# A change to a kernel

A Trainium2 kernel in raw Bass for eight cores. Each change is traced through the code before it is run; then its result is given, and at the end why.

## The inputs

From the reference program:

~~~python
kernel_name = 'mk_seq_preln_d1_jaxref_1024_b41d9e'
def setup_inputs(seed: int = 0):
    np.random.seed(seed)
    _w = jnp.asarray
    def _L0_attn_setup():
        import jax, jax.numpy as jnp
        import numpy as np
        BLOCK = 1024
        def _block_cumsum_flat(x):
            shape = x.shape
            flat = x.reshape(-1, BLOCK)
            y = jnp.cumsum(flat, axis=-1)
            return y.reshape(shape)
        key = jax.random.key(seed)
        k1, k2, k3 = jax.random.split(key, 3)
        b, s, h = (8, 4096, 1024)
        x = jax.random.normal(k1, (b, s, h), dtype=jnp.float32)
        bound = 1.0 / np.sqrt(h)
        W = jax.random.uniform(k2, (h, h), dtype=jnp.float32, minval=-bound, maxval=bound)
        bias = jax.random.uniform(k3, (h,), dtype=jnp.float32, minval=-bound, maxval=bound)
        return {'x': x, 'W': W, 'bias': bias}
    _L0_attn_in = _L0_attn_setup()
    def _L0_ffn_setup():
        import jax, jax.numpy as jnp
        import numpy as np
        D_IN, D_HID = (1024, 4096)
        def _ternary(key, shape):
            return jax.random.randint(key, shape, -1, 2).astype(jnp.float32)
        def _tlin(x, w, s):
            return jnp.einsum('bsi,oi->bso', x, w) * s
        key = jax.random.key(seed)
        ks = jax.random.split(key, 12)
        inv = lambda fan: 1.0 / np.sqrt(fan).astype(np.float32)
        return {'x': jax.random.normal(ks[0], (4, 2048, D_IN), dtype=jnp.float32), 'w1_w': _ternary(ks[1], (D_HID, D_IN)), 'w1_s': jax.random.uniform(ks[2], (D_HID,), dtype=jnp.float32) * inv(D_IN), 'w2_w': _ternary(ks[3], (D_HID, D_IN)), 'w2_s': jax.random.uniform(ks[4], (D_HID,), dtype=jnp.float32) * inv(D_IN), 'h1_w': _ternary(ks[5], (D_HID, D_HID)), 'h1_s': jax.random.uniform(ks[6], (D_HID,), dtype=jnp.float32) * inv(D_HID), 'h2_w': _ternary(ks[7], (D_HID, D_HID)), 'h2_s': jax.random.uniform(ks[8], (D_HID,), dtype=jnp.float32) * inv(D_HID), 'w3_w': _ternary(ks[9], (D_IN, D_HID)), 'w3_s': jax.random.uniform(ks[10], (D_IN,), dtype=jnp.float32) * inv(D_HID)}
    _L0_ffn_in = _L0_ffn_setup()
    _d = {
        "L0_attn_x": _L0_attn_in["x"],
        "L0_attn_W": _L0_attn_in["W"],
        "L0_attn_bias": _L0_attn_in["bias"],
        "L0_ffn_w1_w": _L0_ffn_in["w1_w"],
        "L0_ffn_w1_s": _L0_ffn_in["w1_s"],
        "L0_ffn_w2_w": _L0_ffn_in["w2_w"],
        "L0_ffn_w2_s": _L0_ffn_in["w2_s"],
        "L0_ffn_h1_w": _L0_ffn_in["h1_w"],
        "L0_ffn_h1_s": _L0_ffn_in["h1_s"],
        "L0_ffn_h2_w": _L0_ffn_in["h2_w"],
        "L0_ffn_h2_s": _L0_ffn_in["h2_s"],
        "L0_ffn_w3_w": _L0_ffn_in["w3_w"],
        "L0_ffn_w3_s": _L0_ffn_in["w3_s"],
    }
    _x0 = _d["L0_attn_x"]
    _d["L0_attn_x"] = jax.random.normal(jax.random.fold_in(jax.random.key(seed), 1), (8, 2048, 1024), dtype=_x0.dtype)
    del _x0
    return _d
~~~

## The kernel

This version passes the check below. Parts that the changes do not touch are left out, as marked.

~~~python
import numpy as np
import ml_dtypes
import concourse.bass as bass
import concourse.mybir as mybir
from contextlib import ExitStack
from concourse.bass_utils import run_bass_kernel_spmd
BF16NP = ml_dtypes.bfloat16
F32 = mybir.dt.float32
BF16 = mybir.dt.bfloat16
AF = mybir.ActivationFunctionType
ALU = mybir.AluOpType
ADD, SUB, MUL = ALU.add, ALU.subtract, ALU.mult
P = 128
C = 1024
HT = 512
NCH = 2
TPC = NCH * C
ND = 8
INV_D = 1.0 / 1024.0
EPS = 1e-5
ORDER = (1, 6, 5, 2, 7, 3, 4)
OPENS = {1: 1, 2: 1, 6: 6, 7: 6, 4: 6, 5: 5, 3: 5}
ORDER_FIRST = (1, 3, 2, 6, 5, 7, 4)
OPENS_FIRST = {1: 1, 2: 1, 6: 6, 7: 6, 4: 6, 5: 3, 3: 3}
SECOND_BANK = (5, 4)
NU = 52
NQ = 44
def first(n):
    return n % NU in (16, 32, 48)
def order_of(n):
    return ORDER_FIRST if first(n) else ORDER
def opener(n, p):
    return (OPENS_FIRST if first(n) else OPENS)[p]
def layer_of(i):
    return "w12" if i < 16 else "h1" if i < 32 else "h2" if i < 48 else "w3"
def group_of(n):
    c, i = divmod(n, NU)
    return NQ * c + (i // 2 if i < 16 else i - 8)
def last_unit(q):
    c, g = divmod(q, NQ)
    return NU * c + (2 * g + 1 if g < 8 else g + 8)
def doubled(n):
    c, i = divmod(n, NU)
    return (NU + 16) * c + (2 * (i + 1) if i < 16 else 16 + i + 1)
def pairs_upto(n):
    c, i = divmod(n, NU)
    return 16 * c + min(i + 1, 16)
def hidden_upto(n):
    c, i = divmod(n, NU)
    return 32 * c + max(0, min(i + 1, 48) - 16)
def outs_upto(n):
    c, i = divmod(n, NU)
    return 4 * c + max(0, i + 1 - 48)
def plain_upto(n):
    return n + 1 - outs_upto(n)
PLACES = {}
# ... lines 57 to 65 left out
NORM_PARTS = {3: (0, 1), 4: (1, 3), 5: (3, 4), 6: (4, 6), 8: (6, 8)}
SPILL_PARTS = ((0, 8), (8, 15))
H23_PARTS = {3: (8, 15, 16), 2: (8, 16), 1: (16,)}
T_NO = {}
# ... lines 70 to 76 left out
NEXT = {"w12": "h1", "h1": "h2", "h2": "w3"}
RHS = {1: "B11", 2: "B21", 3: "B22", 4: "T4", 5: "T1", 6: "T2", 7: "T3"}
def tensor_order():
    def norm(k, c):
        return [("LN", k, c, 0), ("LN", k, c, 1)]
    out = [("BIAS",), ("LN", 1, 0, 0)] + [("HH", 0, m) for m in range(4)] + [("LN", 1, 0, 1)]
    out += [("HH", 1, m) for m in range(3)] + norm(1, 1) + [("HH", 1, 3), ("H", 1, 0), ("H", 1, 1)] + norm(2, 0)
    out += [("H", 1, o) for o in range(2, 8)]
    for n in range(NCH * NU):
        out += [("P", n, p) for p in order_of(n)]
        if n == 1:
            out += norm(2, 1)
    return out
PE_AT = {k: i + 1 for i, k in enumerate(tensor_order())}
CHAINS = [k for k in tensor_order() if k[0] != "P" or opener(k[1], k[2]) == k[2]]
CHAIN_AT = {k: i for i, k in enumerate(CHAINS)}
def build_nc():
    nc = bass.Bass("TRN2", target_bir_lowering=False)
    def din(name, shape, dt=F32):
        return nc.dram_tensor(name, shape, dt, kind="ExternalInput").ap()
# ... lines 97 to 109 left out
    outT = nc.dram_tensor("outT", [1024, TPC], F32, kind="ExternalOutput").ap()
    x1d = nc.dram_tensor("x1d", [1024, TPC], F32, kind="Internal").ap()
    xnd = nc.dram_tensor("xnd", [P, 8192], BF16, kind="Internal").ap()
    sp12 = nc.dram_tensor("sp12", [P, 8192], BF16, kind="Internal").ap()
    sp22 = nc.dram_tensor("sp22", [P, 8192], BF16, kind="Internal").ap()
    with ExitStack() as stack:
        ec = stack.enter_context
        def sb(name, n, dt):
            return ec(nc.sbuf_tensor(name, [P, n], dt))
        def sem(name):
            return ec(nc.semaphore(name))
        sl = [sb("sl%d" % i, 8192, BF16) for i in range(9)]
        raw = [sb("raw%d" % i, 8192, BF16) for i in range(2)]
        sums = sb("sums", 3 * 2048, BF16)
        tmp = sb("tmp", 4096, F32)
        x_more = sb("x_more", HT, F32)
        ones_sb = sb("ones_sb", P, BF16)
        s1_sb = sb("s1_sb", 32, F32)
        s2_sb = sb("s2_sb", 32, F32)
        sh1_sb = sb("sh1_sb", 32, F32)
        sh2_sb = sb("sh2_sb", 32, F32)
        s3_sb = sb("s3_sb", 8, F32)
        bias_sb = sb("bias_sb", 8, F32)
        cst = sb("cst", 3, F32)
        ps = [ec(nc.psum_tensor("ps%d" % i, [P, C], F32)) for i in range(4)]
        s_const, s_brow = sem("s_const"), sem("s_brow")
        s_wl = [sem("s_wl%d" % i) for i in range(ND)]
        s_x0l = [[sem("s_x0l%d_%d" % (h, i)) for i in range(ND)] for h in range(2)]
        s_x1l = [sem("s_x1l%d" % i) for i in range(ND)]
        s_x1 = [sem("s_x1_%d" % c) for c in range(NCH)]
        s_xnst, s_xnld = sem("s_xnst"), sem("s_xnld")
        s_w = [[sem("s_w%d_%d" % (i, b)) for b in range(4)] for i in range(2)]
        s_st12 = [sem("s_st12_%d" % i) for i in range(2)]
        s_st22 = [sem("s_st22_%d" % i) for i in range(2)]
        s_b12 = [sem("s_b12_%d" % i) for i in range(2)]
        s_b22 = [sem("s_b22_%d" % i) for i in range(2)]
        s_rx = [[sem("s_rx%d_%d" % (t, i)) for i in range(4)] for t in range(2)]
        s_out = [sem("s_out%d" % i) for i in range(4)]
        s_pe = sem("s_pe")
        v_set, v_bsum, v_wcum, v_bias = sem("v_set"), sem("v_bsum"), sem("v_wcum"), sem("v_bias")
        v_xbf, v_var, v_xc, v_xn = sem("v_xbf"), sem("v_var"), sem("v_xc"), sem("v_xn")
        v_t, v_xh, v_x1 = sem("v_t"), sem("v_xh"), sem("v_x1")
        v_S = {k: sem("v_S%d" % k) for k in (1, 2, 3, 4)}
        v_T = {k: sem("v_T%d" % k) for k in (1, 2, 3, 4)}
        v_X = {k: sem("v_X%d" % k) for k in (1, 2, 3, 4)}
        v_uD = sem("v_uD")
        v_u2, v_q, v_c22, v_c12, v_c21 = sem("v_u2"), sem("v_q"), sem("v_c22"), sem("v_c12"), sem("v_c21")
        v_r12, v_r21, v_r22 = sem("v_r12"), sem("v_r21"), sem("v_r22")
        e_c11 = sem("e_c11")
        a_xbf, a_sq, a_cast, a_mbf, a_msq = sem("a_xbf"), sem("a_sq"), sem("a_cast"), sem("a_mbf"), sem("a_msq")
        a_ln, a_exp = sem("a_ln"), sem("a_exp")
        a_s1, a_s1s, a_g0, a_s22 = sem("a_s1"), sem("a_s1s"), sem("a_g0"), sem("a_s22")
        a_c22, a_c12, a_c21 = sem("a_c22"), sem("a_c12"), sem("a_c21")
        g_xc, g_u0, g_u1 = sem("g_xc"), sem("g_u0"), sem("g_u1")
        block = ec(nc.Block())
        def f32(t, lo, n):
            return t[:, lo // 2: lo // 2 + 2 * n].bitcast(F32)
        def x_t(c, i):
            return f32(sl[2 * c + i // 4], 4096 * (i % 4), C)
        def w_raw(i):
            return f32(sl[4 + i // 4], 4096 * (i % 4), C)
        def w_cum(i):
            return sl[6][:, i * C:(i + 1) * C]
        def xbf(c, i):
            return sl[7 + c][:, i * C:(i + 1) * C]
        def xb2(c, i):
            return sl[4 + c][:, i * C:(i + 1) * C]
        def sq(k, c, i):
            t = {(1, 0): raw[1], (1, 1): raw[0], (2, 0): raw[1], (2, 1): sl[0]}[k, c]
            return t[:, i * C:(i + 1) * C]
        def half(ap, h):
            return ap[:, h * HT:(h + 1) * HT]
        def msq(k, c, h):
            return f32(sl[8], 8192 + 2048 * h, HT) if (k, c) == (2, 1) else tmp[:, 2048 + 512 * h: 2560 + 512 * h]
        def var(k, c, h):
            if (k, c) == (2, 1):
                return f32(sl[8], 12288 + 2048 * h, HT)
            lo = C * (k == 1 and c == 1) + HT * h
            return tmp[:, lo:lo + HT]
        def root1(c):
            return tmp[:, C * c: C * c + C]
# ... lines 191 to 195 left out
        def blk(q, b):
            return raw[q % 2][:, b * 2048:(b + 1) * 2048]
        def ssum(k):
            return sums[:, {1: 0, 2: 1, 4: 2}[k] * 2048: {1: 0, 2: 1, 4: 2}[k] * 2048 + 2048]
        def lhs(q, p):
            if p in (1, 2, 4, 7):
                return blk(q, {1: 0, 2: 1, 7: 2, 4: 3}[p])
            return ssum({5: 1, 6: 2, 3: 4}[p])
        def x_blk(c, i, h, k0=0, k1=4):
            t = sl[PLACES[c, "h1"]["X"]]
            return t[:, (4 * i + k0) * C: (4 * i + k1) * C].rearrange("p (k t) -> p k t", t=C)[:, :, h * HT:(h + 1) * HT]
        def x_sum(c, k):
            t = sl[PLACES[c, "h1"]["XT"]]
            j = {2: 0, 3: 1, 4: 2}[k]
            return t[:, j * 2048:(j + 1) * 2048]
        def x_sum3(c, k):
            return x_sum(c, k).rearrange("p (k t) -> p k t", t=HT)
        def rhs_first(c, p, k):
            if p in (1, 2, 3, 5):
                i, h = {1: (0, 0), 2: (1, 0), 3: (1, 1), 5: (0, 1)}[p]
                return sl[PLACES[c, "h1"]["X"]][:, (4 * i + k) * C + h * HT: (4 * i + k) * C + (h + 1) * HT]
            return x_sum(c, {6: 2, 7: 3, 4: 4}[p])[:, k * HT:(k + 1) * HT]
        def opnd(c, layer, name, k0, k1=None):
            t = sl[PLACES[c, layer][name]]
            return t[:, k0 * HT:(k0 + 1 if k1 is None else k1) * HT]
        def big(c, j):
            return f32(sl[PLACES[c, "h1"]["T4"]], 4096 * j, C)
        def gate0_f(c):
            return big(c, 1)
        def s1_big(c):
            return big(c, 0)
        def u2_big(c):
            return big(c, 2)
        def q_big(c):
            return big(c, 3)
# ... lines 231 to 233 left out
        def stage12(k):
            return tmp[:, 256 * (k % 2): 256 * (k % 2) + 256].bitcast(BF16)
        def stage22(k):
            return tmp[:, 512 + 256 * (k % 2): 512 + 256 * (k % 2) + 256].bitcast(BF16)
        q_h, s1_h, u2_h = tmp[:, 1024:1536], tmp[:, 3072:3584], tmp[:, 3584:4096]
        def x_blocks(c, j):
            if j % 2 == 0:
                return [tmp[:, 512 * b: 512 * b + 512] for b in range(4)]
            t = sl[PLACES[c, "w3"]["free"][1]]
            return [x_more[:, :], tmp[:, 2560:3072], f32(t, 12288, HT), f32(t, 14336, HT)]
        s1_o, u2_o, q_o = tmp[:, 2048:2560], tmp[:, 3072:3584], tmp[:, 3584:4096]
        def bank(key):
            return ps[CHAIN_AT[key] % 4]
        def bank_of(n, p):
            return bank(("P", n, opener(n, p)))
        def one_bank(n, p):
            return half(bank_of(n, p), 1 if first(n) and p in SECOND_BANK else 0)
        def read_out(key):
            if key[0] == "BIAS":
# ... lines 253 to 267 left out
        def xbf_done(c, h, i):
            return (v_xbf, 8 + i + 1) if c else (a_xbf, i + 1) if h else (v_xbf, i + 1)
        def sq_no(k, c, h, i):
            return 8 * h + i + 1 if (k, c) == (1, 0) else 8 + 8 * (2 * (k - 1) + c) + i + 1
        def xc_no(k, c, i):
            return 8 * (2 * (k - 1) + c) + i + 1
        def ln_no(k, c, h):
            return 2 * {(1, 0): 0, (1, 1): 1, (2, 0): 2, (2, 1): 3}[k, c] + h + 1
        @block.sync
        def _(e):
            e.dma_start(out=brow, in_=biasr).then_inc(s_brow, 16)
            def load_half(h):
                for i in range(ND):
                    e.dma_start(out=half(x_t(0, i), h), in_=xT[i * P:(i + 1) * P, h * HT:(h + 1) * HT]
                                ).then_inc(s_x0l[h][i], 16)
# ... lines 283 to 288 left out
            for c in range(NCH):
                for i in range(ND):
                    e.wait_ge(v_x1, ND * c + i + 1)
                    e.dma_start(out=x1d[i * P:(i + 1) * P, c * C:(c + 1) * C], in_=x_t(c, i)).then_inc(s_x1[c], 16)
            e.wait_ge(v_xn, 16)
            e.dma_start(out=xnd, in_=sl[5][:, :]).then_inc(s_xnst, 16)
            def spill(n, k):
# ... lines 296 to 311 left out
                for t in range(2):
                    e.wait_ge(s_st22[t], 16 * ((done + 1 - t) // 2))
                e.wait_ge(s_pe, PE_AT["P", n, 6])
                for t, (k0, k1) in enumerate(SPILL_PARTS):
                    e.dma_start(out=opnd(c, nxt, "B22", k0, k1), in_=sp22[:, k0 * HT:k1 * HT]).then_inc(s_b22[t], 16)
            k = 0
            for c in range(NCH):
                for i in range(16, 48):
                    n = NU * c + i
                    spill(n, k)
                    k += i % 16 < 15
                    if i == 31:
                        for t in range(2):
                            e.wait_ge(s_b12[t], 16 * (2 * c + 1))
                            e.wait_ge(s_b22[t], 16 * (2 * c + 1))
                    if i == 47 and c == 0:
                        for t in range(2):
                            e.wait_ge(s_b12[t], 32)
                            e.wait_ge(s_b22[t], 32)
                def load_residual(j):
                    for b, (t, oh, h) in enumerate(zip(x_blocks(c, j), (0, 0, 1, 1), (0, 1, 0, 1))):
                        o = 4 * oh + j
                        e.dma_start(out=t, in_=x1d[o * P:(o + 1) * P, c * C + h * HT: c * C + (h + 1) * HT]
                                    ).then_inc(s_rx[j % 2][b], 16)
                for j in range(4):
                    n = NU * c + 48 + j
                    if j == 0:
                        e.wait_ge(a_c22, hidden_upto(n))
                        for c2 in range(c + 1):
                            e.wait_ge(s_x1[c2], 128)
                        for t2 in range(2):
                            e.wait_ge(s_st12[t2], 16 * 15 * (c + 1))
                            e.wait_ge(s_st22[t2], 16 * 15 * (c + 1))
                        load_residual(0)
                        e.wait_ge(s_pe, PE_AT["P", n - 1, 4])
                        load_residual(1)
                    elif j < 3:
                        for b in range(4):
                            e.wait_ge(s_out[b], 16 * (4 * c + j))
                        load_residual(j + 1)
                        if c == 0 and j == 1:
                            e.wait_ge(s_xnst, 16)
                            e.dma_start(out=sl[PLACES[1, "h1"]["X"]][:, :], in_=xnd).then_inc(s_xnld, 16)
                    x11, x12, x21, x22 = x_blocks(c, j)
                    for b, t, oh, h, ready, cnt in ((0, x11, 0, 0, e_c11, doubled(n)), (3, x22, 1, 1, v_c22, n + 1),
                                                    (1, x12, 0, 1, v_c12, n + 1), (2, x21, 1, 0, v_c21, n + 1)):
                        o = 4 * oh + j
                        e.wait_ge(ready, cnt)
                        e.dma_start(out=outT[o * P:(o + 1) * P, c * C + h * HT: c * C + (h + 1) * HT], in_=t
                                    ).then_inc(s_out[b], 16)
            for b in range(4):
                e.wait_ge(s_out[b], 16 * 8)
        @block.gpsimd
        def _(e):
            def load(q, b):
                c, g = divmod(q, NQ)
                src, r = (w12, g) if g < 8 else (h1w, g - 8) if g < 24 else (h2w, g - 24) if g < 40 else (w3w, g - 40)
                r = 4 * r + b
                e.dma_start(out=blk(q, b), in_=src[r * P:(r + 1) * P, :]).then_inc(s_w[q % 2][b], 16)
            def refill(q):
                if q + 2 >= NCH * NQ:
                    return
                n = last_unit(q)
                e.wait_ge(s_pe, PE_AT["P", n, 7])
                load(q + 2, 2)
                load(q + 2, 0)
                e.wait_ge(s_pe, PE_AT["P", n, 3])
                load(q + 2, 1)
                e.wait_ge(s_pe, PE_AT["P", n, 4])
                load(q + 2, 3)
            for i in range(ND):
                e.wait_ge(a_mbf, ln_no(1, 0, 0))
                e.tensor_tensor(half(xbf(0, i), 0), half(xbf(0, i), 0), half(mbf, 0), SUB).then_inc(g_xc, 1)
            e.wait_ge(s_pe, PE_AT["LN", 1, 1, 1])
            for b in (2, 3, 0, 1):
                load(0, b)
            e.wait_ge(s_pe, PE_AT["LN", 2, 0, 1])
            for b in (2, 3, 0, 1):
                load(1, b)
            for c in range(NCH):
                for p in range(16):
                    n = NU * c + p
                    if n == 0:
                        e.wait_ge(s_x1[0], 128)
                        e.wait_ge(s_x1[1], 128)
                    q = NQ * c + p // 2
                    if p % 2 == 1:
                        e.wait_ge(s_pe, PE_AT["P", n, 7])
                        load(q + 2, 2)
                        load(q + 2, 0)
                        e.wait_ge(s_pe, PE_AT["P", n, 3])
                        load(q + 2, 1)
                    e.wait_ge(v_c22, n + 1)
                    e.wait_ge(a_c12, hidden_upto(n) + 2 * pairs_upto(n))
                    for h, name in enumerate(("B12", "B22")):
                        e.tensor_tensor(opnd(c, "h1", name, p), half(gate1, h), half(c22_big, h), MUL).then_inc(g_u1, 1)
                    if p % 2 == 1:
                        e.wait_ge(s_pe, PE_AT["P", n, 4])
                        load(q + 2, 3)
                    e.wait_ge(v_c21, n + 1)
                    for h, name in enumerate(("B11", "B21")):
                        e.tensor_tensor(opnd(c, "h1", name, p), half(gate0, h), half(c21_big, h), MUL).then_inc(g_u0, 1)
                for i in range(16, NU):
                    refill(group_of(NU * c + i))
        @block.tensor
        def _(e):
            def wait_banks(key):
                if CHAIN_AT[key] >= 4:
                    e.wait_ge(*read_out(CHAINS[CHAIN_AT[key] - 4]))
            def bias_columns():
                e.wait_ge(v_bsum, 1)
                for t in range(ND):
                    m = e.matmul(bank(("BIAS",))[:, t:t + 1], bsum[:, t * P:(t + 1) * P], cst[0:1, 2:3], start=True, stop=True)
                m.then_inc(s_pe, 1)
# ... lines 426 to 440 left out
            def attn_tile(h, o, i):
                return e.matmul(half(bank(("HH", h, o // 2)), o % 2), w_cum(i)[:, o * P:(o + 1) * P], half(xbf(0, i), h),
                                start=(i == 0), stop=(i == ND - 1), skip_group_check=True)
            def attn_first():
                for i in range(ND):
                    e.wait_ge(v_wcum, i + 1)
                    e.wait_ge(g_xc, i + 1)
                    for o in range(ND):
                        if i == 0 and o % 2 == 0:
                            wait_banks(("HH", 0, o // 2))
                        m = attn_tile(0, o, i)
                        if i == ND - 1 and o % 2 == 1:
                            m.then_inc(s_pe, 1)
            def attn_second(j):
                wait_banks(("HH", 1, j))
                for i in range(ND):
                    if j == 0:
                        e.wait_ge(v_xc, xc_no(1, 0, i))
                    for o in (2 * j, 2 * j + 1):
                        m = attn_tile(1, o, i)
                m.then_inc(s_pe, 1)
            def attn(o):
                wait_banks(("H", 1, o))
                for i in range(ND):
                    if o == 0:
                        e.wait_ge(v_xc, xc_no(1, 1, i))
                    for h in range(2):
                        m = e.matmul(half(bank(("H", 1, o)), h), w_cum(i)[:, o * P:(o + 1) * P], half(xbf(1, i), h),
                                     start=(i == 0), stop=(i == ND - 1))
                m.then_inc(s_pe, 1)
            def weights_ready(n, p):
                q = group_of(n)
                if p in (1, 2, 4):
                    e.wait_ge(s_w[q % 2][{1: 0, 2: 1, 4: 3}[p]], 16 * (q // 2 + 1))
                else:
                    e.wait_ge(v_S[{5: 1, 6: 2, 7: 3, 3: 4}[p]], q + 1)
            def chain_ready(n, p):
                if p == opener(n, p):
                    wait_banks(("P", n, p))
                elif first(n) and p in SECOND_BANK:
                    pass
                elif p == 2:
                    e.wait_ge(a_s1, plain_upto(n))
                    if layer_of(n % NU) == "w3":
                        e.wait_ge(a_s1s, outs_upto(n))
                elif p == 7:
                    e.wait_ge(v_u2, n + 1)
                elif p == 3:
                    e.wait_ge(v_q, n + 1)
                else:
                    e.wait_ge(v_c22, n + 1)
            def first_layer(c, pr):
                n = NU * c + pr
                q = group_of(n)
                for p in ORDER:
                    weights_ready(n, p)
                    chain_ready(n, p)
                    if pr == 0 and p in (1, 2, 3):
                        if c == 0:
                            e.wait_ge(v_xn, ND)
                        else:
                            e.wait_ge(s_xnld, 16)
                    elif pr == 0:
                        e.wait_ge(v_X[{5: 1, 6: 2, 7: 3, 4: 4}[p]], c + 1)
                    for h in range(2):
                        for k in range(4):
                            j = ((2 * (pr % 2) + h) * 4 + k) * P
                            m = e.matmul(half(bank_of(n, p), h), lhs(q, p)[:, j:j + P], rhs_first(c, p, k),
                                         start=(p == opener(n, p) and k == 0), stop=(k == 3), skip_group_check=True)
                    m.then_inc(s_pe, 1)
            def operand_ready(n, p, k):
                c, i = divmod(n, NU)
                l = (i - 16) // 16
                if p == 4:
                    if k in (0, 8):
                        e.wait_ge(v_T[4], T_NO[4, c, l, k + 8])
                elif l == 0:
                    if k in (0, 15):
                        if p in (1, 2, 3):
                            e.wait_ge(g_u1 if p == 3 else g_u0, 2 * (16 * c + max(k + 1, 15)))
                        else:
                            t = {5: 1, 6: 2, 7: 3}[p]
                            e.wait_ge(v_T[t], T_NO[t, c, 0, max(k + 1, 15)])
                elif p == 1:
                    if k == 0:
                        e.wait_ge(e_c11, doubled(n - 1))
                elif p == 2:
                    if k in (0, 15):
                        e.wait_ge(a_c21, 32 * c + 16 * l - (k == 0))
                elif p == 3:
                    if k in (0, 8):
                        e.wait_ge(s_b22[k // 8], 16 * (2 * c + l))
                    if k == 15:
                        e.wait_ge(a_c22, 32 * c + 16 * l)
                elif p == 6:
                    if k in (0, 8):
                        e.wait_ge(v_T[2], T_NO[2, c, l, k + 8])
                elif k == 0:
                    t = {5: 1, 7: 3}[p]
                    e.wait_ge(v_T[t], T_NO[t, c, l, 16])
            def product(n, p, ks):
                c, i = divmod(n, NU)
                for k in ks:
                    if first(n):
                        operand_ready(n, p, k)
                    opens = p == opener(n, p) or (first(n) and p in SECOND_BANK)
                    m = e.matmul(one_bank(n, p), lhs(group_of(n), p)[:, k * P:(k + 1) * P],
                                 opnd(c, layer_of(i), RHS[p], k),
                                 start=(opens and k == 0), stop=(k == 15), skip_group_check=True)
                return m
            def unit(n):
# ... lines 552 to 579 left out
            for c in range(NCH):
                for pr in range(16):
                    first_layer(c, pr)
                    if c == 0 and pr == 1:
                        norm(2, 1, 0)
                        norm(2, 1, 1)
# ... lines 586 to 588 left out
        def _(e):
            def variance(k, c, h):
                e.wait_ge(a_msq, ln_no(k, c, h))
                e.scalar_tensor_tensor(var(k, c, h), half(bank(("LN", k, c, h)), 1), INV_D, msq(k, c, h), MUL, SUB
                                       ).then_inc(v_var, 1)
            def cast(c, i):
                if c == 0:
                    e.wait_ge(s_x0l[0][i], 16)
                    e.tensor_copy(half(xbf(0, i), 0), half(x_t(0, i), 0)).then_inc(v_xbf, 1)
                else:
                    e.wait_ge(s_x1l[i], 16)
                    e.tensor_copy(xbf(1, i), x_t(1, i)).then_inc(v_xbf, 1)
            def center_second(i):
                e.wait_ge(a_mbf, ln_no(1, 0, 1))
                e.tensor_sub(half(xbf(0, i), 1), half(xbf(0, i), 1), half(mbf, 1)).then_inc(v_xc, 1)
            def center(k, c, i):
                t = xbf(c, i) if k == 1 else xb2(c, i)
                e.wait_ge(a_mbf, ln_no(k, c, 1))
                e.tensor_sub(t, t, mbf).then_inc(v_xc, 1)
            def scaled(c, i):
                e.wait_ge(a_exp, ln_no(2, c, 1))
                e.wait_ge(v_xc, xc_no(2, c, i))
                e.tensor_mul(xb2(c, i), xb2(c, i), rbf[c]).then_inc(v_xn, 1)
            def residual_half(o, h):
                b, x = half(bank(("HH", h, o // 2)), o % 2), half(x_t(0, o), h)
                e.wait_ge(s_pe, PE_AT["HH", h, o // 2])
                if o == 0:
                    e.wait_ge(a_exp, ln_no(1, 0, h))
                    e.wait_ge(a_sq, sq_no(1, 0, h, ND - 1))
                    e.wait_ge(*xbf_done(0, h, ND - 1))
                e.tensor_tensor(b, b, half(root1(0), h), MUL).then_inc(v_t, 1)
                e.wait_ge(v_t, ND * h + o + 1)
                e.scalar_tensor_tensor(x, b, bias_sb[:, o:o + 1], x, ADD, ADD).then_inc(v_x1 if h else v_xh, 1)
            def residual(o):
                h = bank(("H", 1, o))
                e.wait_ge(s_pe, PE_AT["H", 1, o])
                if o == 0:
                    e.wait_ge(a_exp, ln_no(1, 1, 1))
                    e.wait_ge(a_sq, sq_no(1, 1, 1, ND - 1))
                    e.wait_ge(*xbf_done(1, 1, ND - 1))
                e.tensor_tensor(h[:, :], h[:, :], root1(1), MUL).then_inc(v_t, 1)
                e.wait_ge(v_t, 2 * ND + o + 1)
                e.scalar_tensor_tensor(x_t(1, o), h[:, :], bias_sb[:, o:o + 1], x_t(1, o), ADD, ADD).then_inc(v_x1, 1)
            def weight_sum(q, k):
                w = s_w[q % 2]
                n = last_unit(q - 1) if q else None
                if k == 1:
                    if q:
                        e.wait_ge(s_pe, PE_AT["P", n, 5])
                    e.wait_ge(w[2], 16 * (q // 2 + 1))
                    e.wait_ge(w[3], 16 * (q // 2 + 1))
                    e.tensor_tensor(ssum(1), blk(q, 2), blk(q, 3), ADD).then_inc(v_S[1], 1)
                elif k == 2:
                    if q:
                        e.wait_ge(s_pe, PE_AT["P", n, 6])
                    e.wait_ge(w[0], 16 * (q // 2 + 1))
                    e.wait_ge(v_S[1], q + 1)
                    e.tensor_tensor(ssum(2), ssum(1), blk(q, 0), SUB).then_inc(v_S[2], 1)
                elif k == 3:
                    e.wait_ge(v_S[1], q + 1)
                    e.wait_ge(w[0], 16 * (q // 2 + 1))
                    e.tensor_tensor(blk(q, 2), blk(q, 0), blk(q, 2), SUB).then_inc(v_S[3], 1)
                else:
                    if q:
                        e.wait_ge(s_pe, PE_AT["P", n, 3])
                    e.wait_ge(w[1], 16 * (q // 2 + 1))
                    e.wait_ge(v_S[2], q + 1)
                    e.tensor_tensor(ssum(4), blk(q, 1), ssum(2), SUB).then_inc(v_S[4], 1)
            def x_sums(c):
                if c == 0:
                    e.wait_ge(v_xn, 8)
                else:
                    e.wait_ge(s_xnld, 16)
                e.tensor_tensor(x_sum3(c, 3), x_blk(c, 1, 1), x_blk(c, 0, 1), SUB).then_inc(v_X[3], 1)
                e.wait_ge(v_X[3], c + 1)
                e.tensor_tensor(x_sum3(c, 2), x_sum3(c, 3), x_blk(c, 0, 0), ADD).then_inc(v_X[2], 1)
                e.tensor_tensor(x_blk(c, 0, 1), x_blk(c, 0, 1), x_blk(c, 0, 0), SUB).then_inc(v_X[1], 1)
                e.wait_ge(v_X[2], c + 1)
                e.tensor_tensor(x_sum3(c, 4), x_blk(c, 1, 0), x_sum3(c, 2), SUB).then_inc(v_X[4], 1)
            def t3(c, layer, k0, k1):
                e.tensor_tensor(opnd(c, layer, "T3", k0, k1), opnd(c, layer, "B22", k0, k1),
                                opnd(c, layer, "B12", k0, k1), SUB).then_inc(v_T[3], 1)
            def t2(c, layer, k0, k1, no):
                e.wait_ge(v_T[3], no)
                e.tensor_tensor(opnd(c, layer, "T2", k0, k1), opnd(c, layer, "T3", k0, k1),
                                opnd(c, layer, "B11", k0, k1), ADD).then_inc(v_T[2], 1)
            def t1(c, layer, k0, k1):
                e.tensor_tensor(opnd(c, layer, "T1", k0, k1), opnd(c, layer, "B12", k0, k1),
                                opnd(c, layer, "B11", k0, k1), SUB).then_inc(v_T[1], 1)
            def t4(c, l):
                layer = ("h1", "h2", "w3")[l]
                for k0, k1 in ((0, 8), (8, 16)):
                    e.tensor_tensor(opnd(c, layer, "T4", k0, k1), opnd(c, layer, "B21", k0, k1),
                                    opnd(c, layer, "T2", k0, k1), SUB).then_inc(v_T[4], 1)
            def first_layer(c, pr):
                n = NU * c + pr
                A, B, D = bank_of(n, 1), bank_of(n, 6), bank_of(n, 5)
                e.wait_ge(s_pe, PE_AT["P", n, 6])
                e.wait_ge(a_s1, plain_upto(n))
                if n:
                    e.wait_ge(a_c12, hidden_upto(n - 1) + 2 * pairs_upto(n - 1))
                e.tensor_tensor(u2_big(c), B[:, :], s1_big(c), ADD).then_inc(v_u2, 1)
                if pr == 0:
                    weight_sum(group_of(n), 3)
                e.wait_ge(s_pe, PE_AT["P", n, 5])
                e.tensor_tensor(q_big(c), D[:, :], s1_big(c), ADD).then_inc(v_q, 1)
                if pr % 2 == 0:
                    weight_sum(group_of(n), 4)
                else:
                    weight_sum(group_of(n) + 1, 1)
                e.wait_ge(s_pe, PE_AT["P", n, 7])
                e.wait_ge(v_q, n + 1)
                if n:
                    e.wait_ge(g_u1, 2 * pairs_upto(n - 1))
                if pr == 0 and c:
                    for b in range(4):
                        e.wait_ge(s_out[b], 64)
                e.tensor_tensor(c22_big, B[:, :], q_big(c), ADD).then_inc(v_c22, 1)
                if pr % 2:
                    weight_sum(group_of(n) + 1, 2)
                e.wait_ge(s_pe, PE_AT["P", n, 3])
                e.wait_ge(v_u2, n + 1)
                e.tensor_tensor(u2_big(c), D[:, :], u2_big(c), ADD).then_inc(v_c12, 1)
                e.wait_ge(s_pe, PE_AT["P", n, 4])
                if n:
                    e.wait_ge(g_u0, 2 * pairs_upto(n - 1))
                e.tensor_tensor(c21_big, B[:, :], s1_big(c), ADD).then_inc(v_c21, 1)
                if pr == 15:
                    weight_sum(group_of(n) + 1, 4)
                if pr % 2:
                    weight_sum(group_of(n) + 1, 3)
                for part in H1_PARTS.get(pr, []):
                    hidden_sums(c, *part)
                if pr == 15:
                    for part in H1_PARTS[16]:
                        hidden_sums(c, *part)
            def hidden_sums(c, t, k0, k1):
                e.wait_ge(g_u1, 2 * (16 * c + k1))
                e.wait_ge(g_u0, 2 * (16 * c + k1))
                if t == 3:
                    if k0 == 0 and c == 0:
                        e.wait_ge(s_xnst, 16)
                        e.wait_ge(s_pe, PE_AT["LN", 2, 1, 1])
                    t3(c, "h1", k0, k1)
                elif t == 2:
                    t2(c, "h1", k0, k1, T_NO[3, c, 0, k1])
                else:
                    e.wait_ge(v_T[2], T_NO[2, c, 0, k1])
                    t1(c, "h1", k0, k1)
            def hidden(n):
                c, i = divmod(n, NU)
                B, D = one_bank(n, 6), one_bank(n, 5)
# ... lines 741 to 814 left out
                e.wait_ge(v_c22, n + 1)
                e.tensor_tensor(s1_h, B2, s1_h, ADD).then_inc(v_c21, 1)
            def outputs(n):
                c, i = divmod(n, NU)
                j = i - 48
                A, B, D = (one_bank(n, p) for p in (1, 6, 5))
                x11, x12, x21, x22 = x_blocks(c, j)
                sa, sb_ = s3_sb[:, j:j + 1], s3_sb[:, 4 + j:5 + j]
                w = 16 * (2 * c + j // 2 + 1)
                q = group_of(n)
                e.wait_ge(s_pe, PE_AT["P", n, 6])
                e.wait_ge(a_s1s, outs_upto(n))
                e.wait_ge(v_c12, n)
                e.tensor_tensor(u2_o, B, s1_o, ADD).then_inc(v_u2, 1)
                weight_sum(q, 3)
                weight_sum(q, 4)
                e.wait_ge(s_pe, PE_AT["P", n, 5])
                e.wait_ge(v_c22, n)
                e.tensor_tensor(q_o, D, s1_o, ADD).then_inc(v_q, 1)
                e.wait_ge(s_pe, PE_AT["P", n, 2])
                e.wait_ge(s_rx[j % 2][0], w)
                e.scalar_tensor_tensor(x11, A, sa, x11, MUL, ADD).then_inc(e_c11, 1)
                e.wait_ge(s_rx[j % 2][3], w)
                e.wait_ge(v_q, n + 1)
                e.scalar_tensor_tensor(x22, q_o, sb_, x22, MUL, ADD).then_inc(v_r22, 1)
                e.wait_ge(s_rx[j % 2][1], w)
                e.wait_ge(v_u2, n + 1)
                e.scalar_tensor_tensor(x12, u2_o, sa, x12, MUL, ADD).then_inc(v_r12, 1)
                e.wait_ge(s_rx[j % 2][2], w)
                e.scalar_tensor_tensor(x21, s1_o, sb_, x21, MUL, ADD).then_inc(v_r21, 1)
                e.wait_ge(s_pe, PE_AT["P", n, 7])
                e.wait_ge(v_r22, outs_upto(n))
                e.scalar_tensor_tensor(x22, B, sb_, x22, MUL, ADD).then_inc(v_c22, 1)
                e.wait_ge(s_pe, PE_AT["P", n, 3])
                e.wait_ge(v_r12, outs_upto(n))
                e.scalar_tensor_tensor(x12, D, sa, x12, MUL, ADD).then_inc(v_c12, 1)
                if q + 1 < NCH * NQ:
                    weight_sum(q + 1, 1)
                    weight_sum(q + 1, 2)
                e.wait_ge(s_pe, PE_AT["P", n, 4])
                e.wait_ge(v_r21, outs_upto(n))
                e.scalar_tensor_tensor(x21, B, sb_, x21, MUL, ADD).then_inc(v_c21, 1)
                if c == 0 and j == 2:
                    x_sums(1)
            def outputs_first(n):
                c, i = divmod(n, NU)
                A, B, B2, D, D2 = (one_bank(n, p) for p in (1, 6, 4, 3, 5))
                x11, x12, x21, x22 = x_blocks(c, 0)
                sa, sb_ = s3_sb[:, 0:1], s3_sb[:, 4:5]
                w = 16 * (2 * c + 1)
                q = group_of(n)
                e.wait_ge(s_pe, PE_AT["P", n, 6])
                e.wait_ge(a_s1s, outs_upto(n))
                e.wait_ge(a_c12, hidden_upto(n) + 2 * pairs_upto(n))
                e.tensor_tensor(u2_o, B, s1_o, ADD).then_inc(v_u2, 1)
                e.wait_ge(s_rx[0][1], w)
                e.scalar_tensor_tensor(x12, D, sa, x12, MUL, ADD).then_inc(v_uD, 1)
                e.wait_ge(a_c21, hidden_upto(n))
                e.wait_ge(v_T[2], T_NO[2, c, 2, 16])
                t4(c, 2)
                e.wait_ge(s_rx[0][0], w)
                e.scalar_tensor_tensor(x11, A, sa, x11, MUL, ADD).then_inc(e_c11, 1)
                e.wait_ge(v_u2, n + 1)
                e.wait_ge(v_uD, 3 * (c + 1))
                e.scalar_tensor_tensor(x12, u2_o, sa, x12, MUL, ADD).then_inc(v_r12, 1)
                e.wait_ge(s_pe, PE_AT["P", n, 5])
                e.wait_ge(v_r12, outs_upto(n))
                e.scalar_tensor_tensor(x12, D2, sa, x12, MUL, ADD).then_inc(v_c12, 1)
                e.wait_ge(s_rx[0][3], w)
                e.scalar_tensor_tensor(x22, D2, sb_, x22, MUL, ADD).then_inc(v_r22, 1)
                e.wait_ge(s_pe, PE_AT["P", n, 7])
                e.tensor_tensor(q_o, B, s1_o, ADD).then_inc(v_q, 1)
                e.wait_ge(v_q, n + 1)
                e.wait_ge(v_r22, outs_upto(n))
                e.scalar_tensor_tensor(x22, q_o, sb_, x22, MUL, ADD).then_inc(v_c22, 1)
                e.wait_ge(s_rx[0][2], w)
                e.scalar_tensor_tensor(x21, q_o, sb_, x21, MUL, ADD).then_inc(v_r21, 1)
                weight_sum(q + 1, 1)
                weight_sum(q + 1, 2)
                e.wait_ge(s_pe, PE_AT["P", n, 4])
                e.wait_ge(v_r21, outs_upto(n))
                e.scalar_tensor_tensor(x21, B2, sb_, x21, MUL, ADD).then_inc(v_c21, 1)
# ... lines 897 to 918 left out
            for o in range(6, 8):
                residual_half(o, 0)
            for i in range(4):
                cast(1, i)
            for o in range(2):
                residual_half(o, 1)
            for i in range(4, 8):
                cast(1, i)
            for o in range(2, 6):
                residual_half(o, 1)
            for h in range(2):
                variance(1, 1, h)
            for i in range(ND):
                center(1, 1, i)
            for o in range(6, 8):
                residual_half(o, 1)
            residual(0)
            residual(1)
            e.wait_ge(v_wcum, ND)
            for k in (1, 2):
                weight_sum(0, k)
            e.wait_ge(v_x1, ND)
            for h in range(2):
                variance(2, 0, h)
            for i in range(ND):
                center(2, 0, i)
            done = 0
            for o in (2, 3, 4):
                residual(o)
                for i in range(done, (2, 5, 8)[o - 2]):
                    scaled(0, i)
                done = (2, 5, 8)[o - 2]
            residual(5)
            x_sums(0)
            residual(6)
            residual(7)
            e.wait_ge(s_const, 96)
            for c in range(NCH):
                for pr in range(16):
                    first_layer(c, pr)
                    if c == 0 and pr == 1:
                        for h in range(2):
                            variance(2, 1, h)
                    if c == 0 and pr in NORM_PARTS:
                        for i in range(*NORM_PARTS[pr]):
                            center(2, 1, i)
                        for i in range(*NORM_PARTS[pr]):
                            scaled(1, i)
                for i in range(16, NU):
                    n = NU * c + i
                    if i in (16, 32):
                        hidden_first(n)
                    elif i < 48:
                        hidden(n)
                    elif i == 48:
                        outputs_first(n)
                    else:
                        outputs(n)
        @block.scalar
        def _(e):
            for dst, src in ((ones_sb, ones_d), (s1_sb, s1c), (s2_sb, s2c), (sh1_sb, sh1c), (sh2_sb, sh2c), (s3_sb, s3c)):
                e.dma_start(out=dst[:, :], in_=src).then_inc(s_const, 16)
            e.wait_ge(v_set, 1)
            def square_half(i, h):
                e.wait_ge(s_x0l[h][i], 16)
                e.activation(half(sq(1, 0, i), h), half(x_t(0, i), h), AF.Square).then_inc(a_sq, 1)
            def square(k, c, i):
                e.activation(sq(k, c, i), x_t(c, i), AF.Square).then_inc(a_sq, 1)
            def cast2(c, o):
                e.wait_ge(v_x1, ND * c + o + 1)
                e.activation(xb2(c, o), x_t(c, o), AF.Copy).then_inc(a_cast, 1)
                square(2, c, o)
            def mean_of(k, c, h):
                S = half(bank(("LN", k, c, h)), 0)
                e.wait_ge(s_pe, PE_AT["LN", k, c, h])
                if (k, c) != (1, 0):
                    e.wait_ge(v_xc, xc_no(k, c, 0) - 1)
                    e.wait_ge(g_xc, ND)
                e.activation(half(mbf, h), S, AF.Copy, scale=INV_D).then_inc(a_mbf, 1)
                e.activation(msq(k, c, h), S, AF.Square, scale=INV_D).then_inc(a_msq, 1)
            def root(k, c, h):
                v = var(k, c, h)
                e.wait_ge(v_var, ln_no(k, c, h))
                e.activation(v, v, AF.Ln, bias=cst[:, 0:1]).then_inc(a_ln, 1)
                e.wait_ge(a_ln, ln_no(k, c, h))
                e.activation(v if k == 1 else half(rbf[c], h), v, AF.Exp, scale=cst[:, 1:2]).then_inc(a_exp, 1)
            def scale2(pr, h):
                return s2_sb[:, 2 * pr + h: 2 * pr + h + 1]
            def first_layer(c, pr):
                n = NU * c + pr
                A = bank_of(n, 1)
                e.wait_ge(s_pe, PE_AT["P", n, 1])
                if n:
                    e.wait_ge(v_u2, n)
                    e.wait_ge(v_c21, n)
                e.activation(s1_big(c), A[:, :], AF.Copy).then_inc(a_s1, 1)
                e.wait_ge(s_pe, PE_AT["P", n, 2])
                for h in range(2):
                    e.activation(half(gate0_f(c), h), half(A, h), AF.Silu,
                                 scale=s1_sb[:, 2 * pr + h: 2 * pr + h + 1]).then_inc(e_c11, 1)
                if n:
                    e.wait_ge(g_u0, 2 * pairs_upto(n - 1))
                e.wait_ge(e_c11, doubled(n))
                for h in range(2):
                    e.activation(half(gate0, h), half(gate0_f(c), h), AF.Copy, scale=scale2(pr, h)).then_inc(a_g0, 1)
                e.wait_ge(v_c22, n + 1)
                for h in range(2):
                    e.activation(half(c22_big, h), half(c22_big, h), AF.Copy, scale=scale2(pr, h)).then_inc(a_s22, 1)
                e.wait_ge(v_c12, n + 1)
                if n:
                    e.wait_ge(g_u1, 2 * pairs_upto(n - 1))
                for h in range(2):
                    e.activation(half(gate1, h), half(u2_big(c), h), AF.Silu,
                                 scale=s1_sb[:, 2 * pr + h: 2 * pr + h + 1]).then_inc(a_c12, 1)
            def hidden(n, k):
                c, i = divmod(n, NU)
                j = i % 16
                nxt = NEXT[layer_of(i)]
                A = one_bank(n, 1)
                sh = sh1_sb if i < 32 else sh2_sb
                lo, hi = sh[:, j:j + 1], sh[:, 16 + j:17 + j]
                e.wait_ge(s_pe, PE_AT["P", n, 1])
                if hidden_upto(n) > 1:
                    e.wait_ge(a_c21, hidden_upto(n) - 1)
                e.activation(s1_h, A, AF.Copy).then_inc(a_s1, 1)
                e.wait_ge(s_pe, PE_AT["P", n, 2])
                e.activation(opnd(c, nxt, "B11", j), A, AF.Gelu, scale=lo).then_inc(e_c11, 1)
                e.wait_ge(v_c22, n + 1)
                if i == 16:
                    e.wait_ge(g_u0, 32 * (c + 1))
                if j < 15 and k >= 2:
                    e.wait_ge(s_st22[k % 2], 16 * (k // 2))
                e.activation(stage22(k) if j < 15 else opnd(c, nxt, "B22", 15), q_h, AF.Gelu, scale=hi).then_inc(a_c22, 1)
                e.wait_ge(v_c12, n + 1)
                if j < 15 and k >= 2:
                    e.wait_ge(s_st12[k % 2], 16 * (k // 2))
                e.activation(stage12(k) if j < 15 else opnd(c, nxt, "B12", 15), u2_h, AF.Gelu, scale=lo).then_inc(a_c12, 1)
                e.wait_ge(v_c21, n + 1)
                e.activation(opnd(c, nxt, "B21", j), s1_h, AF.Gelu, scale=hi).then_inc(a_c21, 1)
            def outputs(n):
                j = n % NU - 48
                A = one_bank(n, 1)
                e.wait_ge(s_pe, PE_AT["P", n, 1])
                e.wait_ge(v_c21, n)
                e.activation(s1_o, A, AF.Copy).then_inc(a_s1s, 1)
# ... lines 1064 to 1093 left out
            for c in range(NCH):
                for pr in range(16):
                    first_layer(c, pr)
                    if c == 0 and pr == 0:
                        for o in range(5, ND):
                            cast2(1, o)
                    if c == 0 and pr == 1:
                        for h in range(2):
                            mean_of(2, 1, h)
                    if c == 0 and pr == 2:
                        for h in range(2):
                            root(2, 1, h)
# ... lines 1106 to 1111 left out
_NC_CACHE = None
def kernel(L0_attn_x, L0_attn_W, L0_attn_bias,
# ... lines 1114 to 1129 left out
    def col(s, n):
        return asc(np.asarray(s, np.float32).reshape(n, P).T)
# ... lines 1132 to 1136 left out
    if _NC_CACHE is None:
        _NC_CACHE = build_nc()
# ... lines 1139 to 1149 left out
~~~

## The check

Each version is built for the chip and then run in the instruction-level simulator with its race detector on. The run must end, and the outputs must be finite and agree with the reference within bounds. A version can fail by a data race, a semaphore race, a deadlock, NaN or inf, wrong values, a read of memory that it has not written, or a refusal by the build. The simulator fills memory that was never written with NaN and refuses most reads of bytes that still belong to an earlier tile. The race detector takes semaphore waits and drains, with what follows from them, as order. Queue order serves between TensorE's matmuls and transposes, except in the row-tile case below; on another engine it does not order a compute instruction's write after an earlier compute instruction's read, whatever the distance. It also counts as data races, when nothing orders them, two engines on one PSUM bank and 32-partition quadrant, reads included; two matmuls from different row tiles of one tiling mode into one bank and quadrant; and two Pool instructions in which different Q7 cores both read or both write the same 16 partitions, the cores being counted from each operand's start partition. A wait on an engine's compute instruction covers its earlier compute instructions. Most reads of SBUF or PSUM bytes last written under another tensor's name are refused, padding included.

## Change 1, to the kernel above

~~~diff
--- before.py
+++ after.py
@@ -144,7 +144,7 @@
         s_b12 = [sem("s_b12_%d" % i) for i in range(2)]
         s_b22 = [sem("s_b22_%d" % i) for i in range(2)]
         s_rx = [[sem("s_rx%d_%d" % (t, i)) for i in range(4)] for t in range(2)]
-        s_out = [sem("s_out%d" % i) for i in range(4)]
+        s_out = [[sem("s_out%d_%d" % (t, i)) for i in range(4)] for t in range(2)]
         s_pe = sem("s_pe")
         v_set, v_bsum, v_wcum, v_bias = sem("v_set"), sem("v_bsum"), sem("v_wcum"), sem("v_bias")
         v_xbf, v_var, v_xc, v_xn = sem("v_xbf"), sem("v_var"), sem("v_xc"), sem("v_xn")
@@ -342,14 +342,18 @@
                         for t2 in range(2):
                             e.wait_ge(s_st12[t2], 16 * 15 * (c + 1))
                             e.wait_ge(s_st22[t2], 16 * 15 * (c + 1))
+                        if c:
+                            for t in range(2):
+                                for b in range(4):
+                                    e.wait_ge(s_out[t][b], 32)
                         load_residual(0)
                         e.wait_ge(s_pe, PE_AT["P", n - 1, 4])
                         load_residual(1)
                     elif j < 3:
                         for b in range(4):
-                            e.wait_ge(s_out[b], 16 * (4 * c + j))
+                            e.wait_ge(s_out[(j - 1) % 2][b], 16 * (2 * c + 1))
                         load_residual(j + 1)
-                        if c == 0 and j == 1:
+                        if c == 0 and j == 2:
                             e.wait_ge(s_xnst, 16)
                             e.dma_start(out=sl[PLACES[1, "h1"]["X"]][:, :], in_=xnd).then_inc(s_xnld, 16)
                     x11, x12, x21, x22 = x_blocks(c, j)
@@ -358,9 +362,10 @@
                         o = 4 * oh + j
                         e.wait_ge(ready, cnt)
                         e.dma_start(out=outT[o * P:(o + 1) * P, c * C + h * HT: c * C + (h + 1) * HT], in_=t
-                                    ).then_inc(s_out[b], 16)
-            for b in range(4):
-                e.wait_ge(s_out[b], 16 * 8)
+                                    ).then_inc(s_out[j % 2][b], 16)
+            for t in range(2):
+                for b in range(4):
+                    e.wait_ge(s_out[t][b], 64)
         @block.gpsimd
         def _(e):
             def load(q, b):
@@ -654,17 +659,23 @@
                     e.wait_ge(w[1], 16 * (q // 2 + 1))
                     e.wait_ge(v_S[2], q + 1)
                     e.tensor_tensor(ssum(4), blk(q, 1), ssum(2), SUB).then_inc(v_S[4], 1)
-            def x_sums(c):
-                if c == 0:
-                    e.wait_ge(v_xn, 8)
-                else:
-                    e.wait_ge(s_xnld, 16)
-                e.tensor_tensor(x_sum3(c, 3), x_blk(c, 1, 1), x_blk(c, 0, 1), SUB).then_inc(v_X[3], 1)
-                e.wait_ge(v_X[3], c + 1)
-                e.tensor_tensor(x_sum3(c, 2), x_sum3(c, 3), x_blk(c, 0, 0), ADD).then_inc(v_X[2], 1)
-                e.tensor_tensor(x_blk(c, 0, 1), x_blk(c, 0, 1), x_blk(c, 0, 0), SUB).then_inc(v_X[1], 1)
-                e.wait_ge(v_X[2], c + 1)
-                e.tensor_tensor(x_sum3(c, 4), x_blk(c, 1, 0), x_sum3(c, 2), SUB).then_inc(v_X[4], 1)
+            def x_sums(c, ks):
+                for k in ks:
+                    if k == 3:
+                        if c == 0:
+                            e.wait_ge(v_xn, 8)
+                        else:
+                            e.wait_ge(s_xnld, 16)
+                        out, t, u, op = x_sum3(c, 3), x_blk(c, 1, 1), x_blk(c, 0, 1), SUB
+                    elif k == 2:
+                        e.wait_ge(v_X[3], c + 1)
+                        out, t, u, op = x_sum3(c, 2), x_sum3(c, 3), x_blk(c, 0, 0), ADD
+                    elif k == 1:
+                        out, t, u, op = x_blk(c, 0, 1), x_blk(c, 0, 1), x_blk(c, 0, 0), SUB
+                    else:
+                        e.wait_ge(v_X[2], c + 1)
+                        out, t, u, op = x_sum3(c, 4), x_blk(c, 1, 0), x_sum3(c, 2), SUB
+                    e.tensor_tensor(out, t, u, op).then_inc(v_X[k], 1)
             def t3(c, layer, k0, k1):
                 e.tensor_tensor(opnd(c, layer, "T3", k0, k1), opnd(c, layer, "B22", k0, k1),
                                 opnd(c, layer, "B12", k0, k1), SUB).then_inc(v_T[3], 1)
@@ -702,7 +713,7 @@
                     e.wait_ge(g_u1, 2 * pairs_upto(n - 1))
                 if pr == 0 and c:
                     for b in range(4):
-                        e.wait_ge(s_out[b], 64)
+                        e.wait_ge(s_out[0][b], 32)
                 e.tensor_tensor(c22_big, B[:, :], q_big(c), ADD).then_inc(v_c22, 1)
                 if pr % 2:
                     weight_sum(group_of(n) + 1, 2)
@@ -845,17 +856,21 @@
                 e.wait_ge(s_pe, PE_AT["P", n, 7])
                 e.wait_ge(v_r22, outs_upto(n))
                 e.scalar_tensor_tensor(x22, B, sb_, x22, MUL, ADD).then_inc(v_c22, 1)
+                if c == 0 and j == 3:
+                    x_sums(1, (3, 2))
                 e.wait_ge(s_pe, PE_AT["P", n, 3])
                 e.wait_ge(v_r12, outs_upto(n))
                 e.scalar_tensor_tensor(x12, D, sa, x12, MUL, ADD).then_inc(v_c12, 1)
                 if q + 1 < NCH * NQ:
                     weight_sum(q + 1, 1)
                     weight_sum(q + 1, 2)
+                if c == 0 and j == 3:
+                    x_sums(1, (1,))
                 e.wait_ge(s_pe, PE_AT["P", n, 4])
                 e.wait_ge(v_r21, outs_upto(n))
                 e.scalar_tensor_tensor(x21, B, sb_, x21, MUL, ADD).then_inc(v_c21, 1)
-                if c == 0 and j == 2:
-                    x_sums(1)
+                if c == 0 and j == 3:
+                    x_sums(1, (4,))
             def outputs_first(n):
                 c, i = divmod(n, NU)
                 A, B, B2, D, D2 = (one_bank(n, p) for p in (1, 6, 4, 3, 5))
@@ -949,7 +964,7 @@
                     scaled(0, i)
                 done = (2, 5, 8)[o - 2]
             residual(5)
-            x_sums(0)
+            x_sums(0, (3, 2, 1, 4))
             residual(6)
             residual(7)
             e.wait_ge(s_const, 96)
@@ -1027,6 +1042,8 @@
                 e.wait_ge(v_c12, n + 1)
                 if n:
                     e.wait_ge(g_u1, 2 * pairs_upto(n - 1))
+                if c and pr == 0:
+                    e.wait_ge(s_out[1][1], 32)
                 for h in range(2):
                     e.activation(half(gate1, h), half(u2_big(c), h), AF.Silu,
                                  scale=s1_sb[:, 2 * pr + h: 2 * pr + h + 1]).then_inc(a_c12, 1)
~~~

### Trace

1. Hunks in diff order.
- `s_out` grows from 4 semaphores to a 2×4 list, indexed by residual parity and block.
- Sync, unit 48 of c=1: new waits for 32 on all eight. The j=1 and j=2 waits are re-indexed.
- The `xnd` reload moves from j=1 to j=2 (c=0).
- Output stores increment `s_out[j % 2][b]`, and the final wait is 64 on all eight.
- `x_sums` takes a list `ks`.
- Vector `first_layer`, pr=0 of c=1: the wait for all four outputs narrows to `s_out[0][b]` ≥ 32.
- `outputs`: `x_sums(1)` leaves the end of j=2 and is split into three places in j=3. The startup call passes `(3, 2, 1, 4)`.
- Scalar `first_layer`, pr=0 of c=1: new wait `s_out[1][1]` ≥ 32 before `gate1` is written.

2. Do the new counts agree? In c=0, parity 0 gets j=0 and j=2, ending at 32. Parity 1 gets j=1 and j=3, ending at 32.
- At j=1 the wait is `s_out[0][b]` ≥ 16·(2·0+1) = 16, which is the store of j=0, before `load_residual(2)` rewrites the even blocks.
- At j=2 it is `s_out[1][b]` ≥ 16, the store of j=1, before `load_residual(3)`.
- In c=1 the same waits are 48 and 48, after the base of 32.
- The end is four stores per semaphore, 64.
Each count names the right store.

3. Can different increments meet one wait? The second increment of each semaphore in a column half is issued after sync has waited for the first. The c=1 increments come after the new 32 waits. The Vector and Scalar waits at pr=0 of c=1 stand ahead of the work that c=1's output units need. No semaphore race follows from these lines.

4. Does the later `xnd` load starve `x_sums`? Sync issues it at j=2 before waiting for the results of j=2. Vector asks for `s_xnld` in j=3, after its j=2 work. TensorE unit 51 does not need `v_X`; unit 52 does. In Vector's unit 51 the `P` 3 and 4 waits concern matmuls that do not depend on `x_sums`. There is no cycle.

5. Does the split keep the orders inside `x_sums`? k=3 reads `x_blk(c, 0, 1)`, which k=1 later overwrites. k=2 waits for `v_X[3]` ≥ c+1 before k=1 is issued, so the read is finished. k=4 waits for `v_X[2]`. Unit 52 waits for each `v_X` at 2, and its p=1, 2 and 3 read blocks (0,0), (1,0) and (1,1), which k=1 does not write. The arithmetic is unchanged.

6. What did the old Vector wait protect? With c=1, pr=0 it ordered all sixteen c=0 stores before `c22_big` and everything that waits on `v_c22`. The new one leaves the j=3 stores to others. Their sources are the odd blocks: `x_more`, `tmp[:, 2560:3072]`, `f32(t, 12288, HT)` and `f32(t, 14336, HT)`, with `t = sl[PLACES[c, "w3"]["free"][1]]`.

7. `x_more`: its next writer is `load_residual(1)` of c=1, after sync's new waits. Closed. `tmp[:, 2560:3072]`: the definitions of `gate0`, `gate1`, `c21_big` and `c22_big` are left out. The old code already wrote `gate0` ahead of any `s_out` order, so an overlap there would have raced before. The added `s_out[1][1]` wait precedes `gate1`, which fits that block. What is printed shows no fault there.

8. The last two blocks, x21 and x22, lie in a big slot. Which slot, and who writes it next? `PLACES` is left out, but liveness narrows it.
- The w3 layer of c=0 needs B11, B21, B22, T1, T2, T3 and T4, seven of the nine slots, leaving two.
- c=1's X (a full slot) and XT (columns 0 to 6144, bytes 0 to 12288) were already being filled during w3 in the old code, so they occupy those two.
- The odd blocks use bytes 12288 to 16384 of `free[1]` while X is loaded whole. So `free[1]` is the XT slot, and x21 and x22 use its unused quarter.

9. Next use of that quarter in c=1. The first layer keeps X and XT live, with B11 to B22, T2, T3 and the `big` area. `t1` waits for `v_T[2]`, which fits T1 being written over B12. In h1 seven operands are live, so the X and XT slots are the places for h2's directly written operands. Scalar `hidden` writes `opnd(c, nxt, "B11", j)` and `opnd(c, nxt, "B21", j)` for j=0..15. For j=12 the columns are 6144 to 6656, bytes 12288 to 13312, the start of x21. Even if the map differs, all nine slots are rewritten before unit 48 of c=1.

10. Is any such write ordered after the j=3 stores of blocks 2 and 3? The waits on `s_out[1][2]` and `s_out[1][3]` are sync's j=2 wait in c=0 (16, only j=1), the new 32 waits at unit 48 of c=1, and the final 64. The middle one is after all h1 hidden writes of c=1. Scalar waits only for `s_out[1][1]`, and Vector only for parity 0. An omitted line could not supply the wait in the old form, since `s_out[b]` is now a list.

11. Could another wait imply it? Sync issues the blocks as 0, 3, 1, 2, so x21 is issued after the x12 that Scalar waits for. Scalar's `hidden` also waits for `s_st22` and `s_st12`, whose c=1 stores come later on the sync queue. But the Trainium skill's page "DMA: Bandwidth & Descriptors" says completion is not FIFO per issuing engine, and the order an author has is the DMA's own semaphore. A later store's completion says nothing about the reading of x21. The old wait on `s_out[2]` and `s_out[3]` at 64 was the order, passed on through `v_c22`, and it is gone.

12. Remaining places: `c22_big` against the even blocks is covered by `s_out[0][b]` ≥ 32, both parity-0 stores. The new waits add no operands, and the twelve changed instructions keep their shapes and engines.

13. Weighing: counts, progress and values hold. The fault found is the DMA read of x21/x22 from the slot in unit 51, unordered with c=1's later write of the same bytes. In time the read would finish long before, so values would stay right, but nothing orders the pair for the detector. The slot map is inferred rather than printed, which leaves some doubt. The forecast is a data race.

Verdict before the run: it fails with a data race (chance of passing: 35 in 100).

### Result

The version passed the check. It also gave the right result on a Trainium2 chip.

## Why change 1 passed

A near version failed with a semaphore race:

~~~text
SemaphoreRace: DVE (I-15296) waits for semaphore $162 s_out0 >= 48, which can be met by SP (I-311) (incremented it to 48) and also by SP (I-319) (incremented it to 64): on hardware the wait may pass after either.
~~~

From that version to this one:

~~~diff
--- before.py
+++ after.py
@@ -145,5 +145,5 @@
         s_b22 = [sem("s_b22_%d" % i) for i in range(2)]
         s_rx = [[sem("s_rx%d_%d" % (t, i)) for i in range(4)] for t in range(2)]
-        s_out = [sem("s_out%d" % i) for i in range(4)]
+        s_out = [[sem("s_out%d_%d" % (t, i)) for i in range(4)] for t in range(2)]
         s_pe = sem("s_pe")
         v_set, v_bsum, v_wcum, v_bias = sem("v_set"), sem("v_bsum"), sem("v_wcum"), sem("v_bias")
@@ -344,6 +344,7 @@
                             e.wait_ge(s_st22[t2], 16 * 15 * (c + 1))
                         if c:
-                            for b in range(4):
-                                e.wait_ge(s_out[b], 64)
+                            for t in range(2):
+                                for b in range(4):
+                                    e.wait_ge(s_out[t][b], 32)
                         load_residual(0)
                         e.wait_ge(s_pe, PE_AT["P", n - 1, 4])
@@ -351,5 +352,5 @@
                     elif j < 3:
                         for b in range(4):
-                            e.wait_ge(s_out[b], 16 * (4 * c + j))
+                            e.wait_ge(s_out[(j - 1) % 2][b], 16 * (2 * c + 1))
                         load_residual(j + 1)
                         if c == 0 and j == 2:
@@ -362,7 +363,8 @@
                         e.wait_ge(ready, cnt)
                         e.dma_start(out=outT[o * P:(o + 1) * P, c * C + h * HT: c * C + (h + 1) * HT], in_=t
-                                    ).then_inc(s_out[b], 16)
-            for b in range(4):
-                e.wait_ge(s_out[b], 16 * 8)
+                                    ).then_inc(s_out[j % 2][b], 16)
+            for t in range(2):
+                for b in range(4):
+                    e.wait_ge(s_out[t][b], 64)
         @block.gpsimd
         def _(e):
@@ -712,5 +714,5 @@
                 if pr == 0 and c:
                     for b in range(4):
-                        e.wait_ge(s_out[b], 48)
+                        e.wait_ge(s_out[0][b], 32)
                 e.tensor_tensor(c22_big, B[:, :], q_big(c), ADD).then_inc(v_c22, 1)
                 if pr % 2:
@@ -1042,5 +1044,5 @@
                     e.wait_ge(g_u1, 2 * pairs_upto(n - 1))
                 if c and pr == 0:
-                    e.wait_ge(s_out[1], 64)
+                    e.wait_ge(s_out[1][1], 32)
                 for h in range(2):
                     e.activation(half(gate1, h), half(u2_big(c), h), AF.Silu,
~~~

The riskiest place is the narrowed Vector wait at unit 52. In the near version each block had one semaphore. Within c=0 sync waits for a store only under `elif j < 3`, so the j=3 store is issued without waiting for the j=2 store. The count 48 therefore did not name one store. The message says this: `s_out0 >= 48` can be met by I-311, which brings it to 48, and by I-319, which brings it to 64.

With `s_out[j % 2][b]`, parity 0 gets only j=0 and j=2. `e.wait_ge(s_out[0][b], 32)` is their full total in c=0, and j=3 counts elsewhere. The j=2 store is issued only after the wait for 16, and the j=3 store only after parity 1's 16.

The j=3 sources may still be being read when c=1 begins. Scalar's `s_out[1][1]` ≥ 32 precedes `gate1`. Within one ring a later packet's write comes after an earlier packet's read, so it also covers the reads of blocks 0 and 3, issued before block 1. Block 2 comes last. Likely it is covered by Scalar's `s_st22` and `s_st12` waits in `hidden`, which count later sync stores. `spill` and the slot map are left out, so that part is inferred.

The trace in hindsight. Step 11 went wrong. It named the later `s_st22` and `s_st12` waits, then discarded them with "A later store's completion says nothing about the reading of x21." For DMAs spread over the same rings, the opposite holds for reads: within one ring, a later packet's write comes after an earlier packet's read.

The DMA page was also misapplied. Its example is a later k=1 DMA against an earlier k=16 one, and 128-partition tiles give k=16. For one queue of one engine it says an earlier descriptor has finished reading when a later one completes, and only a read had to finish here.

By step 9's map, x21 is first hit at j=12, i=28, where `k` is 42. Scalar has by then waited, in unit 27 with k=41, for the k=39 store of unit 25, issued after the outputs. Step 13's "nothing orders the pair for the detector" rests on step 11 and falls with it; by the same rule x22, block 3, was already covered by Scalar's wait on block 1.

Step 10 omitted sync's 48 wait at j=2 of c=1, which is too late to matter. The "twelve changed instructions" of step 12 has no printed count behind it. Steps 2 and 3 recount correctly.

To carry over. When a change narrows a wait on DMA stores, check that no later store on that semaphore can be issued before the counted ones have landed. Before calling a source read unordered, check whether a wait on a later store of the same queue and engines already covers it.
